# A change to a kernel

A Trainium2 kernel in raw Bass. Each change is traced through the code before it is run; then its result is given, and at the end why.

## The inputs

From the reference program:

~~~python
kernel_name = 'mk_xattn_ffn_d1_seqx_r4_72a2ea'
~~~

The reference program's inputs, by name, type and shape:

~~~text
x: float32 [32, 128, 256]
ctx_1024: float32 [32, 128, 256]
L0_xattn_igate_kernel: float32 [768, 4]
L0_xattn_igate_bias: float32 [4]
L0_xattn_fgate_kernel: float32 [768, 4]
L0_xattn_fgate_bias: float32 [4]
L0_xattn_outnorm_scale: float32 [256]
L0_ffn_router_w: float32 [8, 256]
L0_ffn_w1: float32 [8, 256, 1024]
L0_ffn_w2: float32 [8, 1024, 256]
~~~

## The kernel

This version passes the check below. Parts that the changes do not touch are left out, as marked.

~~~python
from contextlib import ExitStack
import numpy as np
import concourse.bass as bass
from concourse import mybir
ALU = mybir.AluOpType
ACT = mybir.ActivationFunctionType
AX = mybir.AxisListType
F32, F16, BF16, I32 = mybir.dt.float32, mybir.dt.float16, mybir.dt.bfloat16, mybir.dt.int32
P = 128
NB, S, D = 32, 128, 256
NH, DH = 4, 64
NE, HID = 8, 1024
G = 4
NG = NB // G
NT = NB * S
CK = D // P
MK = HID // P
R = G * NH
FG = 32
PARTS = 3
KP = 32 * (PARTS - 1) + 32
ROW = D + 4
REGION = NT + P
RING = 3
TILES = -(-(2 * NT // P + NE - 1) // RING) * RING
SPARE = NE * REGION
WSCALE = 16.0
W1, W2 = CK * HID, MK * D
EPS = 1e-5
NEG = -1e30
C_IDENT = 0
C_W8 = C_IDENT + P
C_EBASE = C_W8 + NE
C_THR = C_EBASE + NE
C_TILE = C_THR + NB
C_TOK = C_TILE + TILES
C_F32 = C_TOK + G
B_IDENT = 0
B_MASK = B_IDENT + P
B_SEL = B_MASK + 2 * P
B_HSEL = B_SEL + G * P
B_HMASK = B_HSEL + G * NH * P
B_TRI = B_HMASK + NH
B_ONES = B_TRI + P
C_BF = B_ONES + P
def after(eng, sem, value):
    if isinstance(value, int) and value <= 0:
        return
    eng.wait_ge(sem, value)
def apart(eng, sem):
    eng.sem_inc(sem, 1)
def build(nc, x, ctx_in, ig_k, ig_b, fg_k, fg_b, gamma, router_w, w1, w2, cf, cb, pad_rows, out):
    with ExitStack() as stack:
        def sb(name, shape, dt=F32):
            return stack.enter_context(nc.sbuf_tensor(name, shape, dt))
        def ps(name, shape, dt=F32):
            return stack.enter_context(nc.psum_tensor(name, shape, dt))
        def sem(name):
            return stack.enter_context(nc.semaphore(name))
        rows = nc.dram_tensor("rows", (SPARE + P, ROW), F32, kind="Internal").ap()
        wsplit = nc.dram_tensor("wsplit", (NE, P, 2 * (W1 + W2)), F16, kind="Internal").ap()
# ... lines 62 to 125 left out
        km1 = sb("km1", [P, G])
        km2 = sb("km2", [P, G])
        oh1 = sb("oh1", [P, G, NE])
        oh2 = sb("oh2", [P, G, NE])
        msk = sb("msk", [P, G, NE], F16)
        cum = sb("cum", [P, NE], F16)
        csum = sb("csum", [P, NE])
        sf = sb("sf", [P, 2, G])
        d21 = sb("d21", [P, G])
        e21 = sb("e21", [P, G])
        den = sb("den", [P, G])
        c1 = sb("c1", [P, G])
        c2 = sb("c2", [P, G])
        rb = sb("rb", [P, G, NE])
        a1 = sb("a1", [P, G, NE])
        a2 = sb("a2", [P, G, NE])
        slot = [sb(f"slot{p}", [P, 2, G], I32) for p in range(2)]
        tok = sb("tok", [P, G])
        wcv = [sb(f"wcv{p}", [P, 2 * (W1 + W2)], F16) for p in range(2)]
        wring = sb("wring", [P, RING, 2 * (W1 + W2)], F16)
        wst = [wring[:, p, :].bitcast(F32) for p in range(2)]
        te3 = xn2[:, :, :].rearrange("p r d -> p (r d)")[:, 0:NE * NB].rearrange("p (e j) -> p e j", e=NE)
        te = sb("te", [P, NE])
        ncnt = sb("ncnt", [P, NE])
        ctl = sb("ctl", [P, NE])
        wt = sb("wt", [P, NE])
        le, lw = (t[:, :, :].rearrange("p a n -> p (a n)")[:, 0:TILES * NE].rearrange("p (i e) -> p i e", e=NE)
                  for t in (dt_[0], ct[0]))
        idr = sb("idr", [P, TILES])
        etab = sb("etab", [P, TILES])
        adr = sb("adr", [P, TILES])
        ad2 = sb("ad2", [P, TILES])
        chg = sb("chg", [P, TILES])
        tab = sb("tab", [P, 3, TILES], I32)
        padr = sb("padr", [P, NE], I32)
        xrow = [sb(f"xrow{i}", [P, ROW]) for i in range(RING)]
        free = dt_[0][:, :, :].rearrange("p a n -> p (a n)")
        xT = [free[:, D * i:D * (i + 1)].bitcast(F16).rearrange("p (j n) -> p j n", j=2 * CK) for i in range(RING)]
        gf = [dt_[1][:, a, :] for a in range(2)]
        gh, gl = ([ct[0][:, i, :].bitcast(F16)[:, 4 * P * a:4 * P * (a + 1)].rearrange("p (m n) -> p m n", m=4)
                   for a in range(2)] for i in range(2))
        cw0 = sb("cwd", [P, 1])
        cw = [sb(f"cw{i}", [P, 1]) for i in range(RING)]
        yc = free[:, D * RING:D * (RING + 1)]
        yo = [ct[1][:, :, :].rearrange("p a n -> p (a n)")[:, D * i:D * (i + 1)] for i in range(RING)]
        dst = [sb(f"dst{i}", [P, 1], I32) for i in range(RING)]
        bank = [ps(f"bank{i}", [P, 512]) for i in range(8)]
        T0, T1, KE, KO, DE, DO, UB, SF = bank
        TB, KB, DB = [T0, T1], [KE, KO], [DE, DO]
        VB = [UB, KE, KO, UB]
        LG, RK = DE[:, 0:G * NE], DO[:, 0:G * NE]
        s_cst = sem("constants_loaded")
        s_cbf = sem("selectors_cast")
        s_prep = sem("prepared_by_vector")
        s_prepg = sem("prepared_by_pool")
        s_rwt = sem("router_transposed")
        s_rwc = sem("router_copied")
        s_x = [sem(f"x_loaded{p}") for p in range(2)]
        s_c = [sem(f"ctx_loaded{p}") for p in range(2)]
        s_xc = [sem(f"x_copied{p}") for p in range(2)]
        s_vc = sem("values_centred")
        s_wst = [sem(f"weights_loaded{p}") for p in range(2)]
        s_bn1 = sem("x_stats")
        s_mv1 = sem("x_mean_var")
        s_ve1 = sem("x_var_eps")
        s_rs1 = sem("x_rstd")
        s_xn = sem("x_normed")
        s_tq = sem("qk_transposed")
        s_qk = sem("qk_copied")
        s_gt = sem("gates_summed")
        s_vs = sem("ctx_summed")
        s_vm = sem("ctx_means")
        s_ga = sem("gate_abs")
        s_ge = sem("gate_exp")
        s_gl = sem("gate_log")
        s_gmn = sem("gate_min")
        s_gcs = sem("gate_cumsum")
        s_gi = sem("gate_input")
        s_ng = sem("gate_ng")
        s_gmx = sem("gate_cummax")
        s_gnm = sem("gate_neg_logd")
        s_pt = sem("gate_parts")
        s_gr = sem("gate_rests")
        s_mb = sem("gate_blocks")
        s_nT = sem("neg_logd_transposed")
        s_en = sem("neg_logd_exp")
        s_d = sem("logd_summed")
        s_dt = sem("decay_ready")
        s_kq = sem("kq_ready")
        s_ct = sem("scores_ready")
        s_pv = sem("pv_ready")
        s_u = sem("pv_copied")
        s_sq = sem("pv_squared")
        s_ss = sem("pv_sumsq")
        s_n = sem("normaliser_steps")
        s_hrs = sem("head_rstd")
        s_tt = sem("head_scaled")
        s_tg = sem("head_gamma")
        s_x1 = sem("x1_ready")
        s_x1o = [sem(f"x1_stored{p}") for p in range(2)]
        s_bn2 = sem("x1_stats")
# ... lines 227 to 237 left out
        s_km = sem("top_two_steps")
        s_sl = sem("slot_steps")
        s_sf = sem("slot_sums")
        s_cu = sem("count_steps")
        s_mt = sem("meta_steps")
        s_msk = sem("expert_masks")
        s_e21 = sem("router_exp")
        s_rank = sem("ranks_ready")
        s_slot = sem("slots_ready")
# ... lines 247 to 275 left out
        N_CST = 16 * (7 + 2 * G)
        N_PREP = 6
        def groups(eng, step):
            def group(g):
                return (g, g % 2, g // 2) if 0 <= g < NG else None
            for t in range(-2, 2):
                step(*(group(t + i) for i in (2, 1, 0, -1, -2)))
            with eng.Fori(1, NG // 2 - 1) as q:
                even = [(2 * q + 2 * i, 0, q + i) for i in (1, 0, -1)]
                odd = [(2 * q + 2 * i + 1, 1, q + i) for i in (1, 0, -1)]
                step(even[0], odd[1], even[1], odd[2], even[2])
                step(odd[0], even[0], odd[1], even[1], odd[2])
            for t in range(NG - 2, NG + 2):
                step(*(group(t + i) for i in (2, 1, 0, -1, -2)))
        def tiles(eng, tile):
            for i in range(RING):
                tile(i, i, 0)
            with eng.Fori(1, TILES // RING - 1) as it:
                for i in range(RING):
                    tile(RING * it + i, i, it)
            for i in range(RING):
                tile(TILES - RING + i, i, TILES // RING - 1)
        block = stack.enter_context(nc.Block())
        @block.sync
        def _(sp):
# ... lines 301 to 313 left out
            def load_x(g, p, q):
                after(sp, s_xn, G * (g - 1))
                apart(sp, s_apart["sp"])
                after(sp, s_xc[p], 16 * q)
                if isinstance(g, int) and g == 0:
                    return
                sp.dma_start(xt[p][:, :, :], x[bass.ds(g * G, G)].rearrange("b p d -> p b d")).then_inc(s_x[p], 16)
            def load_c(g, p, q):
                after(sp, s_tq, G * (g - 1))
                after(sp, s_vc, g - 1)
                sp.dma_start(ctn[p][:, :, :], ctx_in[bass.ds(g * G, G)].rearrange("b p d -> p b d")
                             ).then_inc(s_c[p], 16)
            def load_w(g, p, q):
                after(sp, s_wl1, g - 1)
                after(sp, s_wl2, g - 1)
                sp.dma_start(wst[p][:, 0:W1].rearrange("p (c n) -> p c n", c=CK),
                             w1[bass.ds(g, 1)].rearrange("o (c p) n -> p (o c) n", p=P)).then_inc(s_wst[p], 16)
                sp.dma_start(wst[p][:, W1:W1 + W2].rearrange("p (m n) -> p m n", m=MK),
                             w2[bass.ds(g, 1)].rearrange("o (m p) n -> p (o m) n", p=P)).then_inc(s_wst[p], 16)
            def copy_x(g, p, q):
                sp.wait_ge(s_x[p], 16 * (q + 1))
                apart(sp, s_apart["sp"])
                after(sp, s_xn2, G * (g - 1))
                apart(sp, s_apart["sp"])
                after(sp, s_x1o[p], 16 * q)
                sp.dma_start(x1[p][:, :, :], xt[p][:, :, :]).then_inc(s_xc[p], 16)
            def store_x1(g, p, q):
                sp.wait_ge(s_x1, g + 1)
                sp.dma_start(out[bass.ds(g * G * P, G * P), :].rearrange("(b p) d -> p b d", p=P),
                             x1[p][:, :, :]).then_inc(s_x1o[p], 16)
            def store_w(g, p, q):
                sp.wait_ge(s_wl1, g + 1)
                sp.wait_ge(s_wl2, g + 1)
                sp.dma_start(wsplit[bass.ds(g, 1)].rearrange("o p n -> (o p) n"), wcv[p][:, :]).then_inc(s_wo[p], 16)
            def step(k, n, t, m, l):
                if t:
                    copy_x(*t)
                if k:
                    load_c(*k)
                if n:
                    load_w(*n)
                if k:
                    load_x(*k)
                if m:
                    store_w(*m)
                    store_x1(*m)
# ... lines 360 to 364 left out
            for p in range(2):
                sp.wait_ge(s_sc[p], 16 * 2 * G * NG // 2)
                sp.wait_ge(s_wo[p], 16 * NG // 2)
            for e in range(NE):
                r = sp.value_load(padr[0:1, e:e + 1], min_val=e * REGION, max_val=e * REGION + NT)
# ... lines 370 to 372 left out
            def tile(i, k, it):
                after(sp, s_xtp, i - RING + 1)
                after(sp, s_cw, i - RING + 1)
                r = sp.value_load(tab[0:1, 1, bass.ds(i, 1)], min_val=0, max_val=SPARE)
                sp.dma_start(xrow[k][:, :], rows[bass.ds(r, P), :]).then_inc(s_xr[k], 16)
                after(sp, s_m2, 2 * (i - RING + 1))
                e = sp.value_load(tab[0:1, 0, bass.ds(i, 1)], min_val=0, max_val=NE - 1)
                need = sp.value_load(tab[0:1, 2, bass.ds(i, 1)], min_val=0, max_val=1)
                sp.dma_start(wring[:, k, :], wsplit[bass.ds(e, 1)].rearrange("o p n -> (o p) n"),
                             cond=need).then_inc(s_wr[k], 16)
            tiles(sp, tile)
            sp.wait_ge(s_sa, 16 * TILES)
        @block.tensor
        def _(pe):
            pe.wait_ge(s_cst, N_CST)
            for c in range(CK):
                mm = pe.transpose(SF[:, c * NE:(c + 1) * NE], rw[:, c * P:(c + 1) * P], ident[0:NE, 0:NE])
            mm.then_inc(s_rwt, 1)
            pe.wait_ge(s_rwc, 1)
            pe.wait_ge(s_prep, N_PREP + 1)
            pe.wait_ge(s_prepg, 3)
            def turn(g, p, q, b):
                pe.wait_ge(s_xn, G * g + b + 1)
                after(pe, s_qk, G * g + b - 1)
                if b < 2:
                    after(pe, s_rTc, 2 * (g - 3) + b + 1)
                if b == 0:
                    pe.wait_ge(s_c[p], 16 * (q + 1))
                for j in range(CK):
                    pe.transpose(TB[b % 2][:, j * P:(j + 1) * P], xn[:, b, j * P:(j + 1) * P], ident)
                for j in range(CK):
                    mm = pe.transpose(TB[b % 2][:, (CK + j) * P:(CK + j + 1) * P],
                                      ctn[p][:, b, j * P:(j + 1) * P], ident)
                mm.then_inc(s_tq, 1)
            def gates(g, p, q, b):
                pe.wait_ge(s_qk, G * g + b + 1)
                if b == 0:
                    after(pe, s_en, g)
                for j in range(2 * CK):
                    mm = pe.matmul(SF[0:FG + R, 0:P], gate_wb[:, j, b, :], qkT[p][:, b, j, :],
                                   start=(b == 0 and j == 0), stop=(b == G - 1 and j == 2 * CK - 1))
                mm.then_inc(s_gt, 1)
            def neg_logd_turn(g, p, q):
                pe.wait_ge(s_gnm, g + 1)
                after(pe, s_en, g)
                apart(pe, s_apart["pe"])
                pe.transpose(SF[:, 3 * P:3 * P + R], gnm[:, :], ident[0:R, 0:R]).then_inc(s_nT, 1)
            def logd(g, p, q, h):
                after(pe, s_dt, 2 * (2 * g + h))
                if h == 0:
                    after(pe, s_lgc, g - 1)
                    after(pe, s_sl, 3 * g - 5)
                    pe.wait_ge(s_mb, g + 1)
                    pe.wait_ge(s_pt, PARTS * (g + 1))
                for par in range(2):
                    for b2 in range(2):
                        b = 2 * h + b2
                        o = DB[par][:, b2 * 2 * P:(b2 + 1) * 2 * P]
                        hs = B_HSEL + (b * 2 + par) * 2 * P
                        pe.matmul(o, cbf[0:KP, B_SEL + b * P:B_SEL + (b + 1) * P],
                                  mblk[p][:, 2 * par:2 * par + 2, :], start=True, stop=False)
                        pe.matmul(o, parts[p][:, 0, :], cbf[0:KP, hs:hs + 2 * P], start=False, stop=False)
                        mm = pe.matmul(o, cbf[:, B_IDENT:B_IDENT + P], cbf[:, B_MASK:B_MASK + 2 * P],
                                       start=False, stop=True)
                    mm.then_inc(s_d, 1)
            def scores(g, p, q, h):
                after(pe, s_ct, 2 * (2 * g + h))
                if h == 0:
                    after(pe, s_u, G * g - 1)
                    after(pe, s_sq, G * g - 1)
                for b2 in range(2):
                    b = 2 * h + b2
                    for hp in range(2):
                        for par in range(2):
                            rows_ = slice(DH * par, DH * par + DH)
                            o = KB[par][:, (2 * b2 + hp) * P:(2 * b2 + hp + 1) * P]
                            mm = pe.matmul(o, qkT[p][rows_, b, CK + hp, :], qkT[p][rows_, b, hp, :],
                                           start=True, stop=True)
                mm.then_inc(s_kq, 1)
            def values(g, p, q, b):
                pe.wait_ge(s_ct, 2 * (2 * g + (b + 1) // 2 + 1) if b < 3 else 4 * (g + 1))
                if b == 0:
                    pe.wait_ge(s_vc, g + 1)
                if b in (0, 3):
                    after(pe, s_u, G * g + (1 if b else 0))
                    after(pe, s_sq, G * g + (1 if b else 0))
                for h4 in range(NH):
                    c0 = (2 * (b % 2) + h4 // 2) * P
                    mm = pe.matmul(VB[b][:, h4 * (DH + 1):(h4 + 1) * (DH + 1)],
                                   ct[b // 2][:, h4 % 2, c0:c0 + P], vt[p][:, b, h4, :],
                                   start=True, stop=True)
                mm.then_inc(s_pv, 1)
            def router_turn(g, p, q, h):
                pe.wait_ge(s_xn2, G * g + 2 * h + 2)
                after(pe, s_qk, G * (min(g + 3, NG) if isinstance(g, int) else g + 3))
                for b2 in range(2):
                    for j in range(CK):
                        mm = pe.transpose(TB[h][:, (2 * b2 + j) * P:(2 * b2 + j + 1) * P],
                                          xn2[:, 2 * h + b2, j * P:(j + 1) * P], ident)
                mm.then_inc(s_rt, 1)
            def logits(g, p, q):
                after(pe, s_dt, 4 * (min(g + 2, NG) if isinstance(g, int) else g + 2) - 1)
                for b in range(G):
                    pe.wait_ge(s_rTc, 2 * g + b // 2 + 1)
                    for j in range(CK):
                        mm = pe.matmul(LG[:, b * NE:(b + 1) * NE], rT[:, b, j, :], rwT[:, j, :],
                                       start=(j == 0), stop=(j == CK - 1))
                mm.then_inc(s_lg, 1)
            def ranks(g, p, q):
                pe.wait_ge(s_msk, g + 1)
                after(pe, s_dt, 4 * (min(g + 2, NG) if isinstance(g, int) else g + 2))
                after(pe, s_cu, 2 * g)
                pe.matmul(RK, tri_h[:, :], msk[:, :, :], start=True, stop=False, skip_group_check=True)
                for n in range(1, G):
                    pe.matmul(RK[:, n * NE:], ones_h[:, :], msk[:, 0:G - n, :], start=False,
                              stop=False, skip_group_check=True)
                for b in range(G):
                    mm = pe.matmul(RK[:, b * NE:(b + 1) * NE], ones_h[:, :], cum[:, :], start=False,
                                   stop=(b == G - 1), skip_group_check=True)
                mm.then_inc(s_rank, 1)
            def step(k, n, t, m, l):
                if n:
                    turn(*n, 0)
                    turn(*n, 1)
                if l:
                    ranks(*l)
                if n:
                    gates(*n, 0)
                    turn(*n, 2)
                    gates(*n, 1)
                    turn(*n, 3)
                    gates(*n, 2)
                    gates(*n, 3)
                if t:
                    for h in range(2):
                        logd(*t, h)
                        scores(*t, h)
                if m:
                    router_turn(*m, 0)
                    router_turn(*m, 1)
                if t:
                    values(*t, 0)
                    values(*t, 1)
                if m:
                    logits(*m)
                if t:
                    values(*t, 2)
                    values(*t, 3)
                if n:
                    neg_logd_turn(*n)
            groups(pe, step)
            pe.wait_ge(s_meta, NG)
            pe.matmul(T0[:, 0:NE], ones_h[:, :], cum[:, :], start=True, stop=True).then_inc(s_cnt, 1)
            XP, YP, HPS = SF, [KE, KO, UB], [DE, DO]
            xp = XP[:, 0:CK * P].bitcast(F16)
            def turn(i, k, it):
                pe.wait_ge(s_xr[k], 16 * (it + 1))
                after(pe, s_xtc, i)
                xr = xrow[k][:, :].bitcast(F16)
                for j in range(2 * CK):
                    mm = pe.transpose(xp[:, j * P:(j + 1) * P], xr[:, j * P:(j + 1) * P], ident_h[:, :])
                mm.then_inc(s_xtp, 1)
            def hidden(i, k, it, a):
                if a == 0:
                    pe.wait_ge(s_wr[k], 16 * (it + 1))
                    pe.wait_ge(s_xtc, i + 1)
                after(pe, s_gf, 2 * i + a - 1)
                after(pe, s_gh, 2 * i + a - 1)
                for m4 in range(4):
                    m = 4 * a + m4
                    o = HPS[a][:, m4 * P:(m4 + 1) * P]
                    for c in range(CK):
                        hi = wring[:, k, c * HID + m * P:c * HID + (m + 1) * P]
                        lo = wring[:, k, W1 + c * HID + m * P:W1 + c * HID + (m + 1) * P]
                        pe.matmul(o, hi, xT[k][:, c, :], start=(c == 0), stop=False)
                        pe.matmul(o, hi, xT[k][:, CK + c, :], start=False, stop=False)
                        mm = pe.matmul(o, lo, xT[k][:, c, :], start=False, stop=(c == CK - 1))
                mm.then_inc(s_h, 1)
            def output(i, k, a):
                pe.wait_ge(s_gh, 2 * i + a + 1)
                pe.wait_ge(s_glo, 2 * i + a + 1)
                if a == 0:
                    after(pe, s_yo, i - RING + 1)
                for m4 in range(4):
                    w = 2 * W1 + (4 * a + m4) * 2 * D
                    pe.matmul(YP[k][:, 0:2 * D], gh[a][:, m4, :], wring[:, k, w:w + 2 * D],
                              start=(a == 0 and m4 == 0), stop=False, skip_group_check=True)
                    mm = pe.matmul(YP[k][:, D:2 * D], gl[a][:, m4, :], wring[:, k, w:w + D],
                                   start=False, stop=(a == 1 and m4 == 3), skip_group_check=True)
                mm.then_inc(s_m2, 1)
            def tile(i, k, it):
                hidden(i, k, it, 0)
                if not (isinstance(i, int) and i == 0):
                    output(i - 1, (k - 1) % RING, 1)
                hidden(i, k, it, 1)
                if not (isinstance(i, int) and i == TILES - 1):
                    turn(i + 1, (k + 1) % RING, it + (k + 1) // RING)
                output(i, k, 0)
            pe.wait_ge(s_slot, 2 * NG)
            turn(0, 0, 0)
            tiles(pe, tile)
            output(TILES - 1, RING - 1, 1)
        @block.scalar
        def _(act):
            def turned(g, p, q, b):
                act.wait_ge(s_tq, G * g + b + 1)
                if b == 0:
                    after(act, s_kq, 2 * (g - 1))
                act.activation(qkT[p][:, b, :, :], TB[b % 2][:, :].rearrange("p (j n) -> p j n", j=2 * CK),
                               ACT.Copy).then_inc(s_qk, 1)
            def log_sigmoid(g, p, q):
                act.wait_ge(s_gt, G * (g + 1))
                after(act, s_gcs, g)
                act.activation(ga[:, :], SF[FG:FG + R, 0:P], ACT.Abs, bias=gate_b[FG:FG + R, :]).then_inc(s_ga, 1)
                act.wait_ge(s_ga, g + 1)
                act.activation(ge[:, :], ga[:, :], ACT.Exp, scale=-1.0).then_inc(s_ge, 1)
                act.wait_ge(s_ge, g + 1)
                act.activation(gl_[:, :], ge[:, :], ACT.Ln, bias=1.0).then_inc(s_gl, 1)
            def exp_neg_logd(g, p, q):
                act.wait_ge(s_nT, g + 1)
                after(act, s_n, 5 * (g - 1))
                act.activation(en[p][:, :], SF[:, 3 * P:3 * P + R], ACT.Exp).then_inc(s_en, 1)
            def decay(g, p, q, h):
                for par in range(2):
                    act.wait_ge(s_d, 2 * (2 * g + h) + par + 1)
                    after(act, s_ct, 2 * (2 * g + h - 2) + par + 1)
                    act.activation(dt_[h][:, par, :], DB[par][:, :], ACT.Exp).then_inc(s_dt, 1)
            def values(g, p, q, b):
                act.wait_ge(s_pv, G * g + b + 1)
                if b == 0:
                    after(act, s_tt, g)
                    after(act, s_n, 5 * g)
                    after(act, s_ss, g)
                hd = VB[b][:, 0:NH * (DH + 1)].rearrange("p (h d) -> p h d", h=NH)
                act.activation(u[:, NH * b:NH * (b + 1), :], hd, ACT.Copy).then_inc(s_u, 1)
                act.activation(sq[:, NH * b:NH * (b + 1), :], hd[:, :, 0:DH], ACT.Square).then_inc(s_sq, 1)
            def split_w1(g, p, q):
                act.wait_ge(s_wst[p], 32 * (q + 1))
                after(act, s_wo[p], 16 * q)
                act.activation(wcv[p][:, 0:W1], wst[p][:, 0:W1], ACT.Copy, scale=WSCALE).then_inc(s_wh1, 1)
            def scale_w2(g, p, q):
                act.activation(wst[p][:, W1:W1 + W2], wst[p][:, W1:W1 + W2], ACT.Copy, scale=WSCALE).then_inc(s_w16, 1)
            def split_w2(g, p, q):
                act.wait_ge(s_w16, g + 1)
                act.activation(wcv[p][:, 2 * W1:].rearrange("p (m k n) -> p m k n", m=MK, k=2)[:, :, 0, :],
                               wst[p][:, W1:W1 + W2].rearrange("p (m n) -> p m n", m=MK), ACT.Copy
                               ).then_inc(s_wh2, 1)
            def row_high(g, p, q):
                act.wait_ge(s_xn2, G * (g + 1))
                act.wait_ge(s_free, g + 1)
                act.activation(rowb[p][:, :, 0:D // 2].bitcast(F16), xn2[:, :, :], ACT.Copy).then_inc(s_hi, 1)
            def router_turned(g, p, q, h):
                act.wait_ge(s_rt, 2 * g + h + 1)
                if h == 0:
                    after(act, s_lg, g)
                act.activation(rT[:, 2 * h:2 * h + 2, :, :],
                               TB[h][:, :].rearrange("p (b j n) -> p b j n", b=2, j=CK),
                               ACT.Copy).then_inc(s_rTc, 1)
            def router_exp(g, p, q):
                act.wait_ge(s_rk, 10 * g + 8)
                after(act, s_meta, g)
                act.activation(e21[:, :], d21[:, :], ACT.Exp).then_inc(s_e21, 1)
            def step(k, n, t, m, l):
                if t:
                    split_w1(*t)
                if n:
                    for b in range(G):
                        turned(*n, b)
                if t:
                    decay(*t, 0)
                    scale_w2(*t)
                    decay(*t, 1)
                if n:
                    log_sigmoid(*n)
                if t:
                    split_w2(*t)
                if m:
                    row_high(*m)
                    router_turned(*m, 0)
                    router_turned(*m, 1)
                if t:
                    for b in range(G):
                        values(*t, b)
                if n:
                    exp_neg_logd(*n)
                if m:
                    router_exp(*m)
            act.wait_ge(s_cst, N_CST)
            groups(act, step)
            HPS, YP = [DE, DO], [KE, KO, UB]
            def gelu(i, a):
                act.wait_ge(s_h, 2 * i + a + 1)
                after(act, s_glo, 2 * i + a - 1)
                act.activation(gf[a], HPS[a][:, :], ACT.Gelu, scale=1.0 / WSCALE).then_inc(s_gf, 1)
                after(act, s_m2, 2 * i + a - 1)
                act.activation(gh[a][:, :, :], HPS[a][:, :].rearrange("p (m n) -> p m n", m=4), ACT.Gelu,
                               scale=1.0 / WSCALE).then_inc(s_gh, 1)
            def cross(i, k):
                act.wait_ge(s_m2, 2 * i + 2)
                act.wait_ge(s_cw, i + 1)
                after(act, s_yo, i)
                act.activation(yc, YP[k][:, D:2 * D], ACT.Copy, scale=cw[k][:, :]).then_inc(s_yc, 1)
            def tile(i, k, it):
                gelu(i, 0)
                if not (isinstance(i, int) and i == 0):
                    cross(i - 1, (k - 1) % RING)
                gelu(i, 1)
            act.wait_ge(s_ct, 4 * NG)
            tiles(act, tile)
            cross(TILES - 1, RING - 1)
        @block.vector
        def _(dve):
            for p in range(2):
                dve.memset(parts[p][:, :, :], 0.0).then_inc(s_prep, 1)
            dve.memset(cum[:, :], 0.0).then_inc(s_prep, 1)
            dve.memset(gate_wb[:, :, :, :], 0.0).then_inc(s_prep, 1)
            dve.wait_ge(s_cst, N_CST)
            dve.tensor_tensor(gate_w[:, CK:2 * CK, :, :], gate_w[:, CK:2 * CK, :, :],
                              gate_w[:, 2 * CK:3 * CK, :, :], ALU.add).then_inc(s_prep, 1)
            dve.wait_ge(s_prep, N_PREP - 1)
            for b in range(G):
                for i in range(2):
                    cp = dve.tensor_copy(gate_wb[:, :, b, FG * i + NH * b:FG * i + NH * (b + 1)],
                                         gate_w[:, 0:2 * CK, i, :])
            cp.then_inc(s_prep, 1)
            dve.tensor_copy(cbf[:, :], wring[:, RING - 1, :].bitcast(F32)[:, 0:C_BF]).then_inc(s_cbf, 1)
            dve.wait_ge(s_rwt, 1)
            dve.tensor_copy(rwT[:, :, :], SF[:, 0:CK * NE].rearrange("p (c e) -> p c e", c=CK)).then_inc(s_rwc, 1)
            dve.wait_ge(s_prep, N_PREP)
            w8 = cst[:, C_W8:C_W8 + NE].unsqueeze(1).to_broadcast([P, G, NE])
            def spread(t):
                return t[:, :].unsqueeze(2).to_broadcast([P, G, NE])
            def x_stats(g, p, q):
                dve.wait_ge(s_x[p], 16 * (q + 1))
                for b in range(G):
                    after(dve, s_mv1, G * (g - 1) + b + 1)
                    dve.bn_stats(st1[:, b, :], xt[p][:, b, :]).then_inc(s_bn1, 1)
                after(dve, s_xn, G * g)
                after(dve, s_ve1, g)
                for b in range(G):
                    dve.wait_ge(s_bn1, G * g + b + 1)
                    apart(dve, s_apart["dve"])
                    dve.bn_aggr(mv1[:, b, :], st1[:, b, :]).then_inc(s_mv1, 1)
            def x_norm(g, p, q):
                dve.wait_ge(s_rs1, g + 1)
                after(dve, s_tq, G * g)
                for b in range(G):
                    dve.tensor_scalar(xn[:, b, :], xt[p][:, b, :], mv1[:, b, 0:1], rs1[:, b:b + 1],
                                      ALU.subtract, ALU.mult).then_inc(s_xn, 1)
            def ctx_means(g, p, q):
                dve.wait_ge(s_c[p], 16 * (q + 1))
                after(dve, s_vm, g)
                dve.reduce_sum(vsum[:, :], ctn[p][:, :, :].rearrange("p b (h d) -> p (b h) d", h=NH), AX.X
                               ).then_inc(s_vs, 1)
                dve.wait_ge(s_vs, g + 1)
                after(dve, s_vc, g)
                dve.tensor_scalar(vmean[:, :], vsum[:, :], 1.0 / DH, None, ALU.mult).then_inc(s_vm, 1)
            def scores(g, p, q, h):
                dve.wait_ge(s_kq, 2 * g + h + 1)
                after(dve, s_pv, G * (g - 1) + 2 * h + 2)
                for par in range(2):
                    dve.wait_ge(s_dt, 2 * (2 * g + h) + par + 1)
                    dve.scalar_tensor_tensor(ct[h][:, par, :], KB[par][:, :], DH ** -0.5, dt_[h][:, par, :],
                                             ALU.mult, ALU.mult).then_inc(s_ct, 1)
            def x1_stats(g, p, q):
                dve.wait_ge(s_x1, g + 1)
                for b in range(G):
                    after(dve, s_mv2, G * (g - 1) + b + 1)
                    dve.bn_stats(st2[:, b, :], x1[p][:, b, :]).then_inc(s_bn2, 1)
                after(dve, s_xn2, G * g)
                after(dve, s_ve2, g)
                for b in range(G):
                    dve.wait_ge(s_bn2, G * g + b + 1)
                    apart(dve, s_apart["dve"])
                    dve.bn_aggr(mv2[:, b, :], st2[:, b, :]).then_inc(s_mv2, 1)
            def x1_norm(g, p, q):
                dve.wait_ge(s_rs2, g + 1)
                for b in range(G):
                    dve.tensor_scalar(xn2[:, b, :], x1[p][:, b, :], mv2[:, b, 0:1], rs2[:, b:b + 1],
                                      ALU.subtract, ALU.mult).then_inc(s_xn2, 1)
            def split_w1(g, p, q):
                dve.wait_ge(s_wh1, g + 1)
                dve.scalar_tensor_tensor(wcv[p][:, W1:2 * W1], wst[p][:, 0:W1], WSCALE, wcv[p][:, 0:W1],
                                         ALU.mult, ALU.subtract).then_inc(s_wl1, 1)
            def top_two(t, m):
                if m:
                    g = m[0]
                    dve.wait_ge(s_lg, g + 1)
                    after(dve, s_rk, 10 * g)
                    dve.tensor_copy(lg[:, :, :], LG.rearrange("p (b e) -> p b e", b=G)).then_inc(s_lgc, 1)
                if m:
                    dve.wait_ge(s_lgc, g + 1)
# ... lines 765 to 818 left out
            def gates_biased(g, p, q):
                dve.wait_ge(s_ga, g + 1)
                dve.tensor_scalar(gmn[:, :], SF[FG:FG + R, 0:P], gate_b[FG:FG + R, :], 0.0, ALU.add, ALU.min
                                  ).then_inc(s_gmn, 1)
                dve.tensor_scalar(gi[:, :], SF[0:R, 0:P], gate_b[0:R, :], -1.0, ALU.add, ALU.mult
                                  ).then_inc(s_gi, 1)
            def slots(g, p, q):
                dve.wait_ge(s_rank, g + 1)
                dve.wait_ge(s_rk, 10 * g + 10)
                dve.tensor_tensor(rb[:, :, :], RK.rearrange("p (b e) -> p b e", b=G),
                                  cst[:, C_EBASE:C_EBASE + NE].unsqueeze(1).to_broadcast([P, G, NE]),
                                  ALU.add).then_inc(s_sl, 1)
                dve.tensor_tensor(cum[:, :], cum[:, :], csum[:, :], ALU.add).then_inc(s_cu, 2)
                dve.wait_ge(s_e21, g + 1)
                dve.tensor_scalar(den[:, :], e21[:, :], 1.0, None, ALU.add).then_inc(s_mt, 1)
                dve.wait_ge(s_sl, 3 * g + 1)
                dve.tensor_tensor(a1[:, :, :], oh1[:, :, :], rb[:, :, :], ALU.mult).then_inc(s_sl, 1)
                dve.tensor_tensor(a2[:, :, :], oh2[:, :, :], rb[:, :, :], ALU.mult).then_inc(s_sl, 1)
                dve.wait_ge(s_mt, 5 * g + 1)
                dve.reciprocal(c1[:, :], den[:, :]).then_inc(s_mt, 1)
                dve.wait_ge(s_free, g + 1)
                dve.wait_ge(s_sl, 3 * g + 3)
                for k, a in enumerate((a1, a2)):
                    dve.reduce_sum(sf[:, k, :], a[:, :, :], AX.X).then_inc(s_sf, 1)
                dve.wait_ge(s_mt, 5 * g + 2)
                dve.tensor_tensor(c2[:, :], e21[:, :], c1[:, :], ALU.mult).then_inc(s_mt, 1)
                dve.wait_ge(s_sf, 2 * g + 2)
                dve.tensor_copy(slot[p][:, :, :], sf[:, :, :]).then_inc(s_slot, 2)
                dve.wait_ge(s_mt, 5 * g + 3)
                dve.tensor_tensor(den[:, :], c1[:, :], c2[:, :], ALU.subtract).then_inc(s_mt, 1)
                dve.tensor_scalar(rowb[p][:, :, D + 2], c2[:, :], 1.0 / WSCALE, None, ALU.mult)
                dve.tensor_scalar(rowb[p][:, :, D + 3], km1[:, :], -1.0, float(NE), ALU.mult, ALU.add)
                dve.tensor_copy(rowb[p][:, :, D].bitcast(I32), tok[:, :]).then_inc(s_mt, 1)
                dve.wait_ge(s_mt, 5 * g + 5)
                dve.tensor_scalar(tok[:, :], tok[:, :], float(G * P), None, ALU.add)
                dve.tensor_scalar(rowb[p][:, :, D + 1], den[:, :], 1.0 / WSCALE, None, ALU.mult
                                  ).then_inc(s_meta, 1)
            def scans(g, p, q):
                dve.wait_ge(s_gl, g + 1)
                dve.wait_ge(s_gmn, g + 1)
                dve.tensor_tensor_scan(gcs[:, :], gmn[:, :], gl_[:, :], 0.0, ALU.add, ALU.subtract).then_inc(s_gcs, 1)
                dve.wait_ge(s_gcs, g + 1)
                dve.wait_ge(s_gi, g + 1)
                dve.tensor_tensor(gm[:, 0, :], gi[:, :], gcs[:, :], ALU.add).then_inc(s_ng, 1)
                dve.wait_ge(s_ng, g + 1)
                dve.tensor_tensor_scan(gm[:, 1, :], gm[:, 0, :], gm[:, 0, :], 3e38, ALU.min, ALU.min).then_inc(s_gmx, 1)
                dve.wait_ge(s_gmx, g + 1)
                after(dve, s_nT, g)
                dve.tensor_tensor(gnm[:, :], gm[:, 1, :], gcs[:, :], ALU.subtract).then_inc(s_gnm, 1)
            def gate_parts(g, p, q):
                after(dve, s_d, 4 * (g - 1))
                dve.tensor_copy(parts[p][0:R, :, :], gm[:, :, :]).then_inc(s_pt, 1)
                dve.wait_ge(s_pt, PARTS * g + 1)
                dve.tensor_tensor(gr[:, :, :], gm[:, :, :], parts[p][0:R, :, :], ALU.subtract).then_inc(s_gr, 1)
                dve.wait_ge(s_gr, 3 * g + 1)
                dve.tensor_copy(parts[p][32:32 + R, :, :], gr[:, :, :]).then_inc(s_pt, 1)
                dve.tensor_copy(grb[:, :, :], gr[:, :, :]).then_inc(s_gr, 1)
                dve.wait_ge(s_gr, 3 * g + 2)
                dve.tensor_tensor(gr2[:, :, :], gr[:, :, :], grb[:, :, :], ALU.subtract).then_inc(s_gr, 1)
                dve.wait_ge(s_gr, 3 * g + 3)
                dve.tensor_copy(parts[p][64:64 + R, :, :], gr2[:, :, :]).then_inc(s_pt, 1)
                dve.wait_ge(s_pt, PARTS * (g + 1))
                dve.tensor_tensor(mblk[p][:, :, :], parts[p][:, 1:2, :].to_broadcast([KP, NH, P]),
                                  cbf[0:KP, B_HMASK:B_HMASK + NH].unsqueeze(2).to_broadcast([KP, NH, P]),
                                  ALU.mult).then_inc(s_mb, 1)
            def head_norm(g, p, q):
                dve.wait_ge(s_hrs, g + 1)
                after(dve, s_rt, 2 * g)
                after(dve, s_hi, g)
                after(dve, s_lo, g)
                dve.tensor_tensor(hn, u[:, :, 0:DH], hrs[:, :].unsqueeze(2).to_broadcast([P, R, DH]),
                                  ALU.mult).then_inc(s_tt, 1)
                dve.wait_ge(s_tt, g + 1)
                dve.tensor_tensor(xn2[:, :, :], xn2[:, :, :], gam[:, :].unsqueeze(1).to_broadcast([P, G, D]),
                                  ALU.mult).then_inc(s_tg, 1)
            def step(k, n, t, m, l):
                if l:
                    slots(*l)
                if k:
                    x_stats(*k)
                if m:
                    head_norm(*m)
                if n:
                    ctx_means(*n)
                if t:
                    split_w1(*t)
                if m:
                    x1_stats(*m)
                if t:
                    scores(*t, 0)
                if m:
                    x1_norm(*m)
                if t:
                    scores(*t, 1)
                if n:
                    gates_biased(*n)
                    scans(*n)
                if k:
                    x_norm(*k)
                if n:
                    gate_parts(*n)
                top_two(t, m)
            dve.tensor_copy(ident_h[:, :], ident)
            dve.wait_ge(s_cbf, 1)
            dve.tensor_copy(tri_h[:, :], cbf[:, B_TRI:B_TRI + P])
            dve.tensor_copy(tok[:, :], cst[:, C_TOK:C_TOK + G])
            dve.tensor_copy(ones_h[:, :], cbf[:, B_ONES:B_ONES + P]).then_inc(s_prep, 1)
            groups(dve, step)
            step = [0]
            def link(ins):
                step[0] += 1
                ins.then_inc(s_tb, 1)
                dve.wait_ge(s_tb, step[0])
            i_b = cst[:, C_TILE:C_TILE + TILES]
            dve.wait_ge(s_cnt, 1)
            dve.wait_ge(s_lo, NG)
            link(dve.tensor_copy(ncnt[:, :], T0[:, 0:NE]))
            link(dve.tensor_tensor(te3[:, :, :], ncnt[:, :].unsqueeze(2).to_broadcast([P, NE, NB]),
                                   cst[:, C_THR:C_THR + NB].unsqueeze(1).to_broadcast([P, NE, NB]), ALU.is_gt))
            link(dve.reduce_sum(te[:, :], te3[:, :, :], AX.X))
            link(dve.tensor_tensor_scan(ctl[:, :], te[:, :], te[:, :], 0.0, ALU.add, ALU.bypass))
            link(dve.tensor_scalar(wt[:, :], te[:, :], -1.0, float(REGION // P), ALU.mult, ALU.add))
            link(dve.tensor_tensor(le[:, :, :], i_b.unsqueeze(2).to_broadcast([P, TILES, NE]),
                                   ctl[:, :].unsqueeze(1).to_broadcast([P, TILES, NE]), ALU.is_ge))
            link(dve.reduce_sum(idr[:, :], le[:, :, :], AX.X))
            link(dve.tensor_scalar(etab[:, :], idr[:, :], float(NE - 1), None, ALU.min))
            link(dve.tensor_tensor(lw[:, :, :], le[:, :, :], wt[:, :].unsqueeze(1).to_broadcast([P, TILES, NE]),
                                   ALU.mult))
            link(dve.reduce_sum(adr[:, :], lw[:, :, :], AX.X))
            link(dve.tensor_tensor(ad2[:, :], adr[:, :], i_b, ALU.add))
            link(dve.tensor_scalar(adr[:, :], ad2[:, :], float(SPARE // P), float(P), ALU.min, ALU.mult))
            link(dve.memset(chg[:, 0:RING], 1.0))
            link(dve.tensor_tensor(chg[:, RING:TILES], etab[:, RING:TILES], etab[:, 0:TILES - RING], ALU.not_equal))
            link(dve.tensor_copy(tab[:, 0, :], etab[:, :]))
            link(dve.tensor_copy(tab[:, 1, :], adr[:, :]))
            link(dve.tensor_copy(tab[:, 2, :], chg[:, :]))
            dve.tensor_tensor(padr[:, :], ncnt[:, :], cst[:, C_EBASE:C_EBASE + NE], ALU.add).then_inc(s_tab, 1)
            YP = [KE, KO, UB]
            xp = SF[:, 0:CK * P].bitcast(F16)
            def copies(i, k, it):
                dve.wait_ge(s_xtp, i + 1)
                after(dve, s_h, 2 * (i - RING + 1))
                dve.tensor_copy(xT[k], xp.rearrange("p (j n) -> p j n", j=2 * CK)).then_inc(s_xtc, 1)
                after(dve, s_yo, i - RING + 1)
                after(dve, s_yc, i - RING + 1)
                after(dve, s_cw, i)
                dve.tensor_scalar(cw0[:, :], xrow[k][:, D + 3:D + 4], etab[:, bass.ds(i, 1)],
                                  xrow[k][:, D + 1:D + 2], ALU.is_equal, ALU.mult).then_inc(s_cw0, 1)
# ... lines 967 to 970 left out
            def low(i, a):
                dve.wait_ge(s_gf, 2 * i + a + 1)
                dve.wait_ge(s_gh, 2 * i + a + 1)
                after(dve, s_m2, 2 * i + a - 1)
                dve.tensor_tensor(gl[a][:, :, :], gf[a].rearrange("p (m n) -> p m n", m=4),
                                  gh[a][:, :, :], ALU.subtract).then_inc(s_glo, 1)
            def sum_up(i, k):
                dve.wait_ge(s_yc, i + 1)
                after(dve, s_sa, 16 * (i - RING + 1))
                dve.scalar_tensor_tensor(yo[k], YP[k][:, 0:D], cw[k][:, 0:1], yc, ALU.mult, ALU.add
                                         ).then_inc(s_yo, 1)
            def tile(i, k, it):
                low(i, 0)
                if not (isinstance(i, int) and i == 0):
                    sum_up(i - 1, (k - 1) % RING)
                if not (isinstance(i, int) and i == TILES - 1):
                    copies(i + 1, (k + 1) % RING, it + (k + 1) // RING)
                low(i, 1)
# ... lines 989 to 992 left out
        def _(pool):
# ... lines 994 to 999 left out
            def x_rstd(g, p, q):
                pool.wait_ge(s_mv1, G * (g + 1))
                after(pool, s_rs1, g)
                apart(pool, s_apart["pool"])
                pool.tensor_scalar(ve1[:, :], mv1[:, :, 1], EPS, None, ALU.add).then_inc(s_ve1, 1)
                pool.wait_ge(s_ve1, g + 1)
                after(pool, s_xn, G * g)
                pool.tensor_tensor(rs1[:, :], ve1[:, :], mhalf[:, 0:G], ALU.pow).then_inc(s_rs1, 1)
            def centre(g, p, q):
                pool.wait_ge(s_vm, g + 1)
                pool.wait_ge(s_c[p], 16 * (q + 1))
                after(pool, s_pv, G * (g - 1))
                pool.tensor_tensor(vt[p][:, :, :, 0:DH].rearrange("p b h d -> p (b h) d"),
                                   ctn[p][:, :, :].rearrange("p b (h d) -> p (b h) d", h=NH),
                                   vmean[:, :].unsqueeze(2).to_broadcast([P, R, DH]),
                                   ALU.subtract).then_inc(s_vc, 1)
            def head_rstd(g, p, q):
                pool.wait_ge(s_n, 5 * g + 5)
                after(pool, s_tt, g)
                pool.tensor_tensor(hrs[:, :], hv[:, :], mhalf[:, :], ALU.pow).then_inc(s_hrs, 1)
            def residual(g, p, q):
                pool.wait_ge(s_tg, g + 1)
                pool.wait_ge(s_xc[p], 16 * (q + 1))
                pool.tensor_tensor(x1[p][:, :, :], x1[p][:, :, :], xn2[:, :, :], ALU.add).then_inc(s_x1, 1)
            def x1_rstd(g, p, q):
                pool.wait_ge(s_mv2, G * (g + 1))
                after(pool, s_rs2, g)
                apart(pool, s_apart["pool"])
                pool.tensor_scalar(ve2[:, :], mv2[:, :, 1], EPS, None, ALU.add).then_inc(s_ve2, 1)
                pool.wait_ge(s_ve2, g + 1)
                after(pool, s_xn2, G * g)
                pool.tensor_tensor(rs2[:, :], ve2[:, :], mhalf[:, 0:G], ALU.pow).then_inc(s_rs2, 1)
            def split_w2(g, p, q):
                pool.wait_ge(s_wh2, g + 1)
                v = wcv[p][:, 2 * W1:].rearrange("p (m k n) -> p m k n", m=MK, k=2)
                pool.tensor_tensor(v[:, :, 1, :], wst[p][:, W1:W1 + W2].rearrange("p (m n) -> p m n", m=MK),
                                   v[:, :, 0, :], ALU.subtract).then_inc(s_wl2, 1)
            def row_low(g, p, q):
                pool.wait_ge(s_hi, g + 1)
                pool.tensor_tensor(rowb[p][:, :, D // 2:D].bitcast(F16), xn2[:, :, :],
                                   rowb[p][:, :, 0:D // 2].bitcast(F16), ALU.subtract).then_inc(s_lo, 1)
            def scatter(g, p, q, half):
                if half == 0:
                    pool.wait_ge(s_lo, g + 1)
                    pool.wait_ge(s_meta, g + 1)
                    pool.wait_ge(s_slot, 2 * (g + 1))
                    apart(pool, s_apart["pool"])
                for b in (0, 1) if half == 0 else (2, 3):
                    for k in range(2):
                        pool.indirect_dma_start(
                            out=rows[:, :], out_offset=bass.IndirectOffsetOnAxis(ap=slot[p][:, k, b:b + 1], axis=0),
                            in_=rowb[p][:, b, :], in_offset=None).then_inc(s_sc[p], 16)
            def scattered(g, p, q):
                pool.wait_ge(s_sc[p], 16 * 2 * G * (q + 1))
                pool.sem_inc(s_free, 1)
            def step(k, n, t, m, l):
                if k:
                    x_rstd(*k)
                if m:
                    residual(*m)
                if n:
                    centre(*n)
                if m:
                    x1_rstd(*m)
                if l:
                    scatter(*l, 0)
                    scatter(*l, 1)
                if m:
                    row_low(*m)
                if t:
                    split_w2(*t)
                    head_rstd(*t)
                if l:
                    scattered(*l)
            groups(pool, step)
            for p in range(2):
                pool.wait_ge(s_x1o[p], 16 * NG // 2)
            pool.wait_ge(s_init, 32)
            def tile(i, k, it):
                pool.wait_ge(s_yo, i + 1)
                pool.wait_ge(s_cw, i + 1)
                after(pool, s_sa, 16 * i)
                apart(pool, s_apart["pool"])
                pool.indirect_dma_start(
                    out=out[:, :], out_offset=bass.IndirectOffsetOnAxis(ap=dst[k][:, 0:1], axis=0),
                    in_=yo[k], in_offset=None, compute_op=ALU.add).then_inc(s_sa, 16)
# ... lines 1086 to 1113 left out
_INS = ["x", "ctx_1024", "L0_xattn_igate_kernel", "L0_xattn_igate_bias", "L0_xattn_fgate_kernel",
        "L0_xattn_fgate_bias", "L0_xattn_outnorm_scale", "L0_ffn_router_w", "L0_ffn_w1", "L0_ffn_w2"]
def kernel(**inputs):
# ... lines 1117 to 1122 left out
    for name, a in named:
        arrays[f"in_{name}"] = a
        args.append(nc.dram_tensor(f"in_{name}", a.shape, mybir.dt.from_np(a.dtype), kind="ExternalInput").ap())
    out = nc.dram_tensor("out", (NT + P, D), F32, kind="ExternalOutput").ap()
# ... lines 1127 to 1130 left out
~~~

## The check

Each version is built for the chip and then run in the instruction-level simulator with its race detector on. The run must end, and the outputs must be finite and agree with the reference within bounds. A version can fail by a data race, a semaphore race, a deadlock, NaN or inf, wrong values, a read of memory that it has not written, or a refusal by the build. The simulator fills memory that was never written with NaN and refuses most reads of bytes that still belong to an earlier tile.

## Change 1, to the kernel above

~~~diff
--- before.py
+++ after.py
@@ -173,7 +173,8 @@
         T0, T1, KE, KO, DE, DO, UB, SF = bank
         TB, KB, DB = [T0, T1], [KE, KO], [DE, DO]
         VB = [UB, KE, KO, UB]
-        LG, RK = DE[:, 0:G * NE], DO[:, 0:G * NE]
+        LG = DE[:, 0:G * NE]
+        RK = T1[:, 0:G * NE]
         s_cst = sem("constants_loaded")
         s_cbf = sem("selectors_cast")
         s_prep = sem("prepared_by_vector")
@@ -421,7 +422,6 @@
                 after(pe, s_dt, 2 * (2 * g + h))
                 if h == 0:
                     after(pe, s_lgc, g - 1)
-                    after(pe, s_sl, 3 * g - 5)
                     pe.wait_ge(s_mb, g + 1)
                     pe.wait_ge(s_pt, PARTS * (g + 1))
                 for par in range(2):
@@ -465,6 +465,8 @@
             def router_turn(g, p, q, h):
                 pe.wait_ge(s_xn2, G * g + 2 * h + 2)
                 after(pe, s_qk, G * (min(g + 3, NG) if isinstance(g, int) else g + 3))
+                if h == 1:
+                    after(pe, s_sl, 3 * g - 2)
                 for b2 in range(2):
                     for j in range(CK):
                         mm = pe.transpose(TB[h][:, (2 * b2 + j) * P:(2 * b2 + j + 1) * P],
@@ -480,7 +482,7 @@
                 mm.then_inc(s_lg, 1)
             def ranks(g, p, q):
                 pe.wait_ge(s_msk, g + 1)
-                after(pe, s_dt, 4 * (min(g + 2, NG) if isinstance(g, int) else g + 2))
+                after(pe, s_qk, G * (min(g + 4, NG) if isinstance(g, int) else g + 4))
                 after(pe, s_cu, 2 * g)
                 pe.matmul(RK, tri_h[:, :], msk[:, :, :], start=True, stop=False, skip_group_check=True)
                 for n in range(1, G):
@@ -494,15 +496,14 @@
                 if n:
                     turn(*n, 0)
                     turn(*n, 1)
-                if l:
-                    ranks(*l)
-                if n:
                     gates(*n, 0)
                     turn(*n, 2)
                     gates(*n, 1)
                     turn(*n, 3)
                     gates(*n, 2)
                     gates(*n, 3)
+                if l:
+                    ranks(*l)
                 if t:
                     for h in range(2):
                         logd(*t, h)
@@ -638,6 +639,8 @@
                 if n:
                     for b in range(G):
                         turned(*n, b)
+                if l:
+                    router_exp(*l)
                 if t:
                     decay(*t, 0)
                     scale_w2(*t)
@@ -655,8 +658,6 @@
                         values(*t, b)
                 if n:
                     exp_neg_logd(*n)
-                if m:
-                    router_exp(*m)
             act.wait_ge(s_cst, N_CST)
             groups(act, step)
             HPS, YP = [DE, DO], [KE, KO, UB]
@@ -892,8 +893,6 @@
                 dve.tensor_tensor(xn2[:, :, :], xn2[:, :, :], gam[:, :].unsqueeze(1).to_broadcast([P, G, D]),
                                   ALU.mult).then_inc(s_tg, 1)
             def step(k, n, t, m, l):
-                if l:
-                    slots(*l)
                 if k:
                     x_stats(*k)
                 if m:
@@ -901,18 +900,20 @@
                 if n:
                     ctx_means(*n)
                 if t:
-                    split_w1(*t)
+                    scores(*t, 0)
+                if l:
+                    slots(*l)
                 if m:
                     x1_stats(*m)
                 if t:
-                    scores(*t, 0)
+                    scores(*t, 1)
                 if m:
                     x1_norm(*m)
-                if t:
-                    scores(*t, 1)
                 if n:
                     gates_biased(*n)
                     scans(*n)
+                if t:
+                    split_w1(*t)
                 if k:
                     x_norm(*k)
                 if n:
~~~

### Trace

1. The diff, in order.
   - RK moves from bank DO to T1[:, 0:32] (bank 1). LG stays in DE.
   - PE `logd`, h == 0: loses `after(pe, s_sl, 3 * g - 5)`.
   - PE `router_turn`, h == 1: gains `after(pe, s_sl, 3 * g - 2)`.
   - PE `ranks`: the s_dt wait becomes s_qk >= 4*min(g+4, NG).
   - PE `step`: `ranks(*l)` moves from after turn 1 to after gates 3.
   - ACT: `router_exp` runs for l, after `turned`, instead of for m at the end of the step.
   - DVE: `slots(*l)` goes after `scores(*t, 0)`, `scores(*t, 1)` precedes `x1_norm`, and `split_w1` goes after `scans`.

2. Group numbering. NG = 8. In step T, k=T+2, n=T+1, t=T, m=T-1 and l=T-2. Steps -2..1 are peeled, the loop gives T=2..5, and the tail is T=6..9. In the loop's even half, T=2q passes l=even[2]=2q-2, which matches. A `min` is needed only for integer groups: at T=5, l=3 gives 4*7=28, which is at most 32. At T=6, l=4 gives 32. At T=9, l=7 is capped at 32.

3. Does `ranks(l)` overwrite T1 while ACT still reads it?
   - T1 holds turns 1 and 3 of n = l+3. ACT `turned` increments s_qk once per b, and s_qk >= 4(l+4) = 4(n+1) means that all four copies of n are done.
   - The older reader is `router_turned(l, 1)` of step T-1. PE `logits(l)` waited for s_rTc >= 2l+2 in that step.
   - At T=2, l=0: s_qk >= 16 covers groups 0..3, and n=3. At T=9 there is no n, and 32 covers everything. ACT reads and PE writes of T1 are ordered.

4. Does anything overwrite or touch T1 before DVE reads RK?
   - The reader is `dve.tensor_tensor(rb[:, :, :], RK.rearrange(...)...).then_inc(s_sl, 1)`, which brings s_sl to 3l+1.
   - The next PE write to T1 is `router_turn(m, 1)` with m=l+1, and its wait is 3(l+1)-2 = 3l+1. Exact.
   - For m=0 the value is -2 and is skipped, and no l exists at T=1. For m=1 (T=2) it is 1, the first read.
   - The next step's `turn(n', 1)` with n'=T+2 waits s_rTc >= 2(n'-3)+2 = 2m+2, so `router_turned(m, 1)` is done, itself behind that transpose.
   - At T=9 no m exists. PE next writes T0, after `s_meta` reaches NG. The FFN uses SF, KE, KO, UB, DE and DO.
   - ACT reads T1 next only from data that PE wrote behind the s_sl wait, so DVE and ACT do not meet in the bank.

5. Is the accumulation in T1 sound? The transposes leave bits and data there. The first `ranks` matmul has start=True over all 32 columns of 128 partitions, and the rest have start=False within those columns. No other T1 write lies between them on PE. The Trainium skill's PSUM page says that a first_mm matmul clears the bits of its bank and quadrants and overwrites, so stale transposes do not leak in. No partial sum of another group is open in T1; the gates accumulate in SF and were finished by gates 3.

6. What did the removed `logd` wait protect? It kept DO from being overwritten by par=1 before RK was read. RK has left DO. The DE side keeps `after(pe, s_lgc, g - 1)`. The dropped s_dt wait in `ranks` guarded DO against ACT's decay reads, which no longer matters. In the FFN, `hidden` writes DO after the s_slot wait, behind scores that consumed the decay. Nothing is left open.

7. Is `router_exp(l)` still right on d21 and e21?
   - It waits s_rk >= 10l+8, produced by `top_two` for m=l in step T-1, whose lines are partly left out.
   - Next d21 writer: `top_two` with m=l+1 at the end of DVE step T. `slots(l)` has already waited s_e21 >= l+1.
   - e21: it waits s_meta >= l, so `slots(l-1)` has finished reading. The same chain orders den between groups.
   - The last trip: T=9 has l=7, and `step` calls `router_exp` for it. Each group gets one call.

8. Could the new orders form a cycle? For a middle step T=4 (n=5, t=4, m=3, l=2):
   - PE turns of 5 need s_xn from DVE step 3. Gates need ACT `turned`, which needs s_kq 8 from PE step 3.
   - `ranks(2)` needs s_msk 3 (DVE step 3) and s_cu 4 (slots(1), step 3).
   - ACT `router_exp(2)` needs DVE step 3 only. Decay(4, 0) then needs PE `logd(4, 0)`, which needs s_mb 5, from step 3.
   - DVE `scores(4, 0)` needs s_kq 9, which PE gives before it waits for anything from `slots(2)`. `slots(2)` then finds s_rank 3 and s_e21 3 already reachable.
   - PE `scores(4, 1)` needs s_ct 18, from DVE `scores(4, 0)`, ahead of `slots`. DVE `scores(4, 1)` then gets s_kq 10.
   - PE `router_turn(3, 0)` needs s_xn2 14, from `x1_norm(3)`, now after `scores(4, 1)`, whose PE half is already issued. `router_turn(3, 1)` needs s_sl 7, from `slots(2)`.
   - `x1_norm` needs rs2. Pool's `x1_rstd(3)` precedes `scatter(2)`, and needs only x1_stats.
   The chain runs forward only.

9. Does late `split_w1(t)` starve anyone?
   - SP `load_w(n)` in step T waits s_wl1 >= T, which is the split of T-1 in DVE step T-1. Before that, SP's `copy_x(T)` waits only for x1 norms of group T-2, also DVE step T-1.
   - `store_w(m)` waits s_wl1 >= T, the same. ACT `split_w1(T+1)` next step uses the load of step T.
   - Reuse of wcv[p] is two groups away, held by s_wo, whose store waits for s_wl1. The wring loads wait for both s_wo totals. No race or starvation here.

10. Does moving `slots` uncover same-engine hazards?
   - The order slots(l), then top_two(m=l+1) is unchanged, and `x1_stats(m)`, with waits on its own completions, lies between them whenever m exists. km1, oh1, oh2 and csum are read before being rewritten.
   - cum is rewritten after s_rank >= l+1, so PE has finished its read; msk likewise.
   - rowb and slot are guarded by s_free >= l+1. The initial s_free increments are in left-out Pool lines. Scatter(l-2) belongs to step T-2, so a two-buffer credit is still available, and Pool's `scattered(l)` still follows `slots(l)`.
   - `xn2`: `head_norm(m)` still precedes x1_norm(m), and its s_rt, s_hi and s_lo waits refer to step T-1 work.

11. Are the new operands legal? DVE reads one PSUM input (RK) and an SBUF constant. Thirty-two fp32 columns fit in bank T1. RK keeps its shape and slices, and no allocation grows.

12. Weighing. The riskiest new access is the DVE read of RK in T1, between transposes of n and router transposes of m. It is closed on one side by s_qk >= 4(l+4) and on the other by `after(pe, s_sl, 3 * g - 2)`, which equals 3l+1 exactly. Deadlock was the second candidate, and step 8 found only forward edges. The residual risk lies in the left-out lines of `top_two`. The forecast is that this version passes.

Verdict before the run: it passes the check (chance of passing: 90 in 100).

### Result

The version passed the check.

## Why change 1 passed

A near version deadlocked:

~~~text
DeadlockException: Deadlock detected!
simulate(): machine quiescent with 5 timeline(s) still parked — deadlock:
  Core 0: PE waits for DVE, DVE waits for PE.
  The program has branches, so an instruction said to be still to come may never run.
  Core 0: PE is stuck at I-1277 (EventSemaphore, just before kernel.py:432): slot_steps (Sem167) is 0 and must be >= 1. DVE I-3829 (TensorTensor, kernel.py:827) would add 1, but comes 6 instructions after I-5666, where DVE is stuck; 17 more instructions would add to it.
[cut]
~~~

From that version to this one:

~~~diff
--- before.py
+++ after.py
@@ -174,5 +174,6 @@
         TB, KB, DB = [T0, T1], [KE, KO], [DE, DO]
         VB = [UB, KE, KO, UB]
-        LG, RK = DE[:, 0:G * NE], DO[:, 0:G * NE]
+        LG = DE[:, 0:G * NE]
+        RK = T1[:, 0:G * NE]
         s_cst = sem("constants_loaded")
         s_cbf = sem("selectors_cast")
@@ -422,5 +423,4 @@
                 if h == 0:
                     after(pe, s_lgc, g - 1)
-                    after(pe, s_sl, 3 * g - 5)
                     pe.wait_ge(s_mb, g + 1)
                     pe.wait_ge(s_pt, PARTS * (g + 1))
@@ -466,4 +466,6 @@
                 pe.wait_ge(s_xn2, G * g + 2 * h + 2)
                 after(pe, s_qk, G * (min(g + 3, NG) if isinstance(g, int) else g + 3))
+                if h == 1:
+                    after(pe, s_sl, 3 * g - 2)
                 for b2 in range(2):
                     for j in range(CK):
@@ -481,5 +483,5 @@
             def ranks(g, p, q):
                 pe.wait_ge(s_msk, g + 1)
-                after(pe, s_dt, 4 * (min(g + 2, NG) if isinstance(g, int) else g + 2))
+                after(pe, s_qk, G * (min(g + 4, NG) if isinstance(g, int) else g + 4))
                 after(pe, s_cu, 2 * g)
                 pe.matmul(RK, tri_h[:, :], msk[:, :, :], start=True, stop=False, skip_group_check=True)
~~~

Moving `slots(*l)` behind `scores(*t, 0)` on DVE is safe only if PE can issue `scores(*t, 0)` without a result from `slots(l)`. The near version kept RK in DO and kept `after(pe, s_sl, 3 * g - 5)` in `logd`, h == 0. At t = 2 that asks for s_sl >= 1, which is the `rb` add of `slots(0)` in the same step. DVE reaches it only after `scores(2, 0)`, whose `dve.wait_ge(s_kq, 2 * g + h + 1)` needs the PE matmuls behind that very `logd`. The message fits: PE is stuck with `slot_steps` at 0 needing 1, and the DVE TensorTensor that adds it lies behind DVE's own stop. That stop is likely the s_kq wait, since its line is cut.

Here RK sits in T1, so `logd` needs no s_sl. The protection moved to `after(pe, s_sl, 3 * g - 2)` in `router_turn`, h == 1, which is 3l+1 for m = l+1. PE issues both `scores` halves before it, so DVE can get through `slots`. On the other side `ranks` waits s_qk >= 4(l+4), all four copies of n, and therefore has to stand behind `turn(*n, 3)`, as it now does. The deciding rule comes from the code: each queue issues in order, and no wait may need something queued behind its own dependant.

The trace in hindsight. The forecast was right. Step 8 decided it, with steps 3 and 4 for the bank. Step 6 explained what the removed wait protected, but did not note that keeping it would close a cycle from t = 2. Two side statements are false. Step 8: "needs only x1_stats"; `x1_rstd(3)` also has `after(pool, s_xn2, G * g)`, here 12, met by `x1_norm(2)` in step 3. Step 9: "waits only for x1 norms of group T-2"; `copy_x` also waits for s_x[p] and s_x1o[p]. Neither changes the finding. Steps 7, 8 and 10 rested partly on left-out `top_two` lines, and step 10 on unseen initial s_free increments; the pass settles these for the simulator, while a chip is not run.

To carry over. When a consumer block moves behind another on one engine, check each other engine's wait for its results: that wait must not precede work which the moved block now queues behind. If a buffer changes bank, move its overwrite guard to the new bank's next writer.
